# First full version of the two-layer graph kernel: hand-scheduled LSTM and batch-norm megakernel on five engines

A Trainium2 kernel in raw Bass, reviewed for correctness before it was run.

## The reference

~~~python
import numpy as np
import jax
import jax.numpy as jnp
def _softmax(x, axis=-1):
    return jax.nn.softmax(x, axis=axis)
def _gelu(x):
    return jax.nn.gelu(x, approximate=True)
def _silu(x):
    return jax.nn.silu(x)
def _sigmoid(x):
    return jax.nn.sigmoid(x)
def _layernorm(x, axis=-1, eps=1e-05):
    m = jnp.mean(x, axis=axis, keepdims=True)
    v = jnp.var(x, axis=axis, keepdims=True)
    return (x - m) / jnp.sqrt(v + eps)
def _scatter_add(tgt, idx, src, axis=0):
    return tgt.at[idx].add(src)
def _segment_sum(src, seg, n):
    return jax.ops.segment_sum(src, seg, n)
kernel_name = 'mk_adj_resnorm_d2_adj_r2_fa58e3'
def setup_inputs(seed: int=0):
    np.random.seed(seed)
    _w = jnp.asarray
    def _rec_inputs():
        import jax
        import jax.numpy as jnp
        _gk = jax.random.key(seed)
        x = -0.000125 + 0.9999 * jax.random.normal(jax.random.fold_in(_gk, 1), (128, 128, 128), jnp.float32)
        _w = (1.0 + jnp.arange(128, dtype=jnp.float32)) ** (-0.5)
        _w = _w / _w.mean()
        _pij = jnp.clip(0.0625 * _w[:, None] * _w[None, :], 0.0, 1.0)
        _a = jax.random.uniform(jax.random.fold_in(_gk, 2), (128, 128)) < _pij
        _a = jnp.logical_or(_a, jnp.swapaxes(_a, -1, -2))
        _a = jnp.logical_or(_a, jnp.eye(128, dtype=bool))
        _af = _a.astype(jnp.float32)
        _af = _af * jax.random.uniform(jax.random.fold_in(_gk, 3), (128, 128), jnp.float32, 0.05, 0.000488281)
        adj = _af
        return (x, adj)
    x, adj = _rec_inputs()
    def _L0_gnn_setup():
        import jax, jax.numpy as jnp
        import numpy as np
        B, T, D, H = (64, 1024, 128, 128)
        MAX_SKIP = 4
        def _lstm_last(Wih, Whh, bih, bhh, xs):
            N, _, Hd = xs.shape
            bias = bih + bhh
            def step(carry, x_t):
                h, c = carry
                g = x_t @ Wih.T + h @ Whh.T + bias
                i, f, gg, o = jnp.split(g, 4, axis=-1)
                c = jax.nn.sigmoid(f) * c + jax.nn.sigmoid(i) * jnp.tanh(gg)
                h = jax.nn.sigmoid(o) * jnp.tanh(c)
                return ((h, c), None)
            init = (jnp.zeros((N, Hd), xs.dtype), jnp.zeros((N, Hd), xs.dtype))
            (h_last, _), _ = jax.lax.scan(step, init, jnp.swapaxes(xs, 0, 1))
            return h_last
        key = jax.random.key(seed)
        ks = jax.random.split(key, 8)
        s = 0.05
        x = jax.random.normal(ks[0], (B, T, D), jnp.float32)
        adj = jax.random.uniform(ks[1], (T, T), jnp.float32) / T
        Wg0 = jax.random.normal(ks[2], (D, H), jnp.float32) * s
        bg0 = jnp.zeros((H,), jnp.float32)
        Wg1 = jax.random.normal(ks[3], (H, H), jnp.float32) * s
        bg1 = jnp.zeros((H,), jnp.float32)
        Wih = jax.random.normal(ks[4], (MAX_SKIP, 4 * H, H), jnp.float32) * s
        Whh = jax.random.normal(ks[5], (MAX_SKIP, 4 * H, H), jnp.float32) * s
        bih = jax.random.normal(ks[6], (MAX_SKIP, 4 * H), jnp.float32) * s
        bhh = jax.random.normal(ks[7], (MAX_SKIP, 4 * H), jnp.float32) * s
        return dict(x=x, adj=adj, Wg0=Wg0, bg0=bg0, Wg1=Wg1, bg1=bg1, Wih=Wih, Whh=Whh, bih=bih, bhh=bhh)
    _L0_gnn_all = _L0_gnn_setup()
    _L0_gnn_in = {k: v for k, v in _L0_gnn_all.items() if k in ('Wg0', 'bg0', 'Wg1', 'bg1', 'Wih', 'Whh', 'bih', 'bhh')}
    del _L0_gnn_all
    def _L1_gnn_setup():
        import jax, jax.numpy as jnp
        import numpy as np
        EPS = 1e-05
        def _batchnorm(x, gamma, beta):
            mu = jnp.mean(x, axis=0)
            var = jnp.var(x, axis=0)
            return (x - mu) * jax.lax.rsqrt(var + EPS) * gamma + beta
        key = jax.random.key(seed)
        ks = jax.random.split(key, 4)
        b, n, d, h, o = (32, 1024, 128, 256, 128)
        features = jax.random.normal(ks[0], (b, n, d), dtype=jnp.float32)
        A = jax.random.uniform(ks[1], (n, n), dtype=jnp.float32)
        lim1 = float(np.sqrt(6.0 / (d + h)))
        W1 = jax.random.uniform(ks[2], (h, d), minval=-lim1, maxval=lim1, dtype=jnp.float32)
        b1 = jnp.zeros((h,), jnp.float32)
        lim2 = float(np.sqrt(6.0 / (h + o)))
        W2 = jax.random.uniform(ks[3], (o, h), minval=-lim2, maxval=lim2, dtype=jnp.float32)
        b2 = jnp.zeros((o,), jnp.float32)
        g1 = jnp.ones((h,), jnp.float32)
        be1 = jnp.zeros((h,), jnp.float32)
        g2 = jnp.ones((o,), jnp.float32)
        be2 = jnp.zeros((o,), jnp.float32)
        return {'features': features, 'A': A, 'W1': W1, 'b1': b1, 'g1': g1, 'be1': be1, 'W2': W2, 'b2': b2, 'g2': g2, 'be2': be2}
    _L1_gnn_all = _L1_gnn_setup()
    _L1_gnn_in = {k: v for k, v in _L1_gnn_all.items() if k in ('W1', 'b1', 'g1', 'be1', 'W2', 'b2', 'g2', 'be2')}
    del _L1_gnn_all
    return {'x': x, 'adj': adj, 'L0_gnn_Wg0': _L0_gnn_in['Wg0'], 'L0_gnn_bg0': _L0_gnn_in['bg0'], 'L0_gnn_Wg1': _L0_gnn_in['Wg1'], 'L0_gnn_bg1': _L0_gnn_in['bg1'], 'L0_gnn_Wih': _L0_gnn_in['Wih'], 'L0_gnn_Whh': _L0_gnn_in['Whh'], 'L0_gnn_bih': _L0_gnn_in['bih'], 'L0_gnn_bhh': _L0_gnn_in['bhh'], 'L1_gnn_W1': _L1_gnn_in['W1'], 'L1_gnn_b1': _L1_gnn_in['b1'], 'L1_gnn_g1': _L1_gnn_in['g1'], 'L1_gnn_be1': _L1_gnn_in['be1'], 'L1_gnn_W2': _L1_gnn_in['W2'], 'L1_gnn_b2': _L1_gnn_in['b2'], 'L1_gnn_g2': _L1_gnn_in['g2'], 'L1_gnn_be2': _L1_gnn_in['be2']}
def reference(x, adj, L0_gnn_Wg0, L0_gnn_bg0, L0_gnn_Wg1, L0_gnn_bg1, L0_gnn_Wih, L0_gnn_Whh, L0_gnn_bih, L0_gnn_bhh, L1_gnn_W1, L1_gnn_b1, L1_gnn_g1, L1_gnn_be1, L1_gnn_W2, L1_gnn_b2, L1_gnn_g2, L1_gnn_be2):
    import jax
    import jax.numpy as jnp
    def _L0_gnn_ref(x, adj, Wg0, bg0, Wg1, bg1, Wih, Whh, bih, bhh):
        import jax, jax.numpy as jnp
        import numpy as np
        B, T, D, H = (64, 1024, 128, 128)
        MAX_SKIP = 4
        def _lstm_last(Wih, Whh, bih, bhh, xs):
            N, _, Hd = xs.shape
            bias = bih + bhh
            def step(carry, x_t):
                h, c = carry
                g = x_t @ Wih.T + h @ Whh.T + bias
                i, f, gg, o = jnp.split(g, 4, axis=-1)
                c = jax.nn.sigmoid(f) * c + jax.nn.sigmoid(i) * jnp.tanh(gg)
                h = jax.nn.sigmoid(o) * jnp.tanh(c)
                return ((h, c), None)
            init = (jnp.zeros((N, Hd), xs.dtype), jnp.zeros((N, Hd), xs.dtype))
            (h_last, _), _ = jax.lax.scan(step, init, jnp.swapaxes(xs, 0, 1))
            return h_last
        h = jax.nn.relu(jnp.einsum('ts,bsh->bth', adj, x @ Wg0 + bg0))
        h = jax.nn.relu(jnp.einsum('ts,bsh->bth', adj, h @ Wg1 + bg1))
        Bv, Tv, Hd = h.shape
        for p in range(1, MAX_SKIP + 1):
            nw = Tv // p
            wins = h[:, :nw * p, :].reshape(Bv * nw, p, Hd)
            last = _lstm_last(Wih[p - 1], Whh[p - 1], bih[p - 1], bhh[p - 1], wins)
            idx = jnp.arange(nw) * p + (p - 1)
            h = h.at[:, idx, :].set(last.reshape(Bv, nw, Hd))
        return h
    def _L1_gnn_ref(features, A, W1, b1, g1, be1, W2, b2, g2, be2):
        import jax, jax.numpy as jnp
        import numpy as np
        EPS = 1e-05
        def _batchnorm(x, gamma, beta):
            mu = jnp.mean(x, axis=0)
            var = jnp.var(x, axis=0)
            return (x - mu) * jax.lax.rsqrt(var + EPS) * gamma + beta
        b, n, d = features.shape
        A_norm = A + jnp.eye(n, dtype=A.dtype)
        deg = jnp.sum(A_norm, axis=0) + jnp.sum(A_norm, axis=1) - jnp.diagonal(A_norm)
        dinv = jax.lax.rsqrt(deg)
        A_hat = A_norm * dinv[:, None] * dinv[None, :]
        agg = jnp.einsum('nm,bmd->bnd', A_hat, features)
        x = agg.reshape(-1, d)
        h = jax.nn.relu(_batchnorm(x @ W1.T + b1, g1, be1))
        out = h @ W2.T + b2
        out = _batchnorm(out, g2, be2)
        return out.reshape(b, n, -1)
    x = _layernorm(x + _L0_gnn_ref(x, adj, L0_gnn_Wg0, L0_gnn_bg0, L0_gnn_Wg1, L0_gnn_bg1, L0_gnn_Wih, L0_gnn_Whh, L0_gnn_bih, L0_gnn_bhh), axis=-1)
    x = _layernorm(x + _L1_gnn_ref(x, adj, L1_gnn_W1, L1_gnn_b1, L1_gnn_g1, L1_gnn_be1, L1_gnn_W2, L1_gnn_b2, L1_gnn_g2, L1_gnn_be2), axis=-1)
    return x
_drawn_inputs = setup_inputs
def setup_inputs(seed=0):
    import zlib
    import numpy as np
    out = dict(_drawn_inputs(seed))
    spreads = {'L0_gnn_bg0': (0.0, 0.8),
     'L0_gnn_bg1': (0.0, 0.8),
     'L1_gnn_b1': (0.0, 0.8),
     'L1_gnn_g1': (1.0, 0.2),
     'L1_gnn_be1': (0.0, 0.1),
     'L1_gnn_b2': (0.0, 0.8),
     'L1_gnn_g2': (1.0, 0.2),
     'L1_gnn_be2': (0.0, 0.1)}
    factors = {'L0_gnn_Wg0': 8.0,
     'L0_gnn_Wg1': 8.0,
     'L0_gnn_Wih': 7.17,
     'L0_gnn_Whh': 8.0,
     'L0_gnn_bih': 2.795,
     'L0_gnn_bhh': 2.813}
    for name, (base, spread) in spreads.items():
        noise = np.random.default_rng([zlib.crc32(name.encode()), seed]).standard_normal(out[name].shape)
        drawn = base * np.exp(spread * noise) if base else spread * noise
        out[name] = jnp.asarray(drawn.astype(out[name].dtype))
    for name, factor in factors.items():
        out[name] = (out[name] * factor).astype(out[name].dtype)
    return out
~~~

## The kernel

A first version; none has passed the check yet.

The kernel runs both residual layers on one core, with batches in groups of eight and two groups in flight. The first layer is two graph mixes and four windowed LSTM passes, with fp16 high/low weight and state pairs standing in for fp32. Pre-activations of the second layer stay in SBUF in `z`, so each batch norm gathers its statistics in one sweep and is applied in the next. Every cross-engine dependency is an explicit semaphore; for the semaphores in `S` the target is derived from `count_signals()`.

~~~python
from contextlib import ExitStack
import numpy as np
import concourse.bass as bass
from concourse import mybir
F32 = mybir.dt.float32
F16 = mybir.dt.float16
ALU = mybir.AluOpType
ACT = mybir.ActivationFunctionType
P = 128
BANK = 512
EPS = 1e-5
GB = 8
SKIPS = (2, 3, 4)
W_SCALE = 2.0 ** 6
H_SCALE = 2.0 ** 14
GATES_FIRST = ("i", "g", "o")
GATES_NEXT = ("i", "g", "f", "o")
GATE_AT = {"i": 0, "f": 1, "g": 2, "o": 3}
LSTM_JOBS = [("lstm", 1, c) for c in range(2)] + [("lstm", p, k) for p in SKIPS for k in range(p)]
JOBS = [("mix0",), ("lin0",), ("lin1",), ("mix1",)] + LSTM_JOBS + [("norm",), ("agg",), ("z1",)]
def gates_of(job):
    return GATES_FIRST if job[1] == 1 or job[2] == 0 else GATES_NEXT
def count_signals():
    total, at = {}, {}
    def signal(sem, key):
        total[sem] = total.get(sem, 0) + 1
        at[sem, key] = total[sem]
    for job in JOBS:
        kind = job[0]
        if kind == "lstm":
            for g in gates_of(job):
                signal("gates_full", (job, g))
                signal("gate_ready", (job, g))
            signal("tanh_cell", job)
            for what in ("input", "kept", "cell") if "f" in gates_of(job) else ("cell",):
                signal("cell_part", (job, what))
            for what in ("h", "high", "low"):
                signal("hidden", (job, what))
            continue
        for n in range(4 if kind == "z1" else 2):
            signal("product_full", (job, n))
        if kind in ("mix0", "lin0", "mix1", "agg"):
            for n in range(2):
                signal("evacuated", (job, n))
        if kind in ("lin0", "lin1"):
            for n in range(2):
                signal("biased", (job, n))
        if kind == "norm":
            for n in range(2):
                signal("residual", n)
            for n in range(1, 4):
                signal("moments", n)
            signal("rstd", 0)
            signal("normed", 0)
        if kind == "z1":
            for n in range(4):
                signal("z_stored", n)
            signal("z_stats", "bn")
            signal("z_stats", "kept")
    return total, at
def gnn_lstm_kernel(nc, x, adj, adjT, w0, b0_rep, w1, b1_rep, wih1, b_ih, b_hh, wr, gw1, gw2, vec1, vec2, out):
    NB = x.shape[0] * GB
    HALVES = x.shape[0]
    GROUPS = HALVES // 2
    HW = GB * P
    CHUNKS = HALVES * 2
    PER, AT = count_signals()
    x1_dram = nc.dram_tensor("x1_kept", [HALVES, P, HW], F32, kind="Internal").ap()
    with ExitStack() as ctx:
        def sb(name, shape, dt=F32):
            return ctx.enter_context(nc.sbuf_tensor(name, shape, dt))
        def sem(name):
            return ctx.enter_context(nc.semaphore(name))
        adj_sb = sb("adj_sb", [P, P])
        adjT_sb = sb("adjT_sb", [P, P])
        ahatT = sb("ahatT", [P, P])
        ident = sb("ident", [P, P])
        ident16 = sb("ident16", [P, P], F16)
        w0_sb = sb("w0_sb", [P, P])
        w1_sb = sb("w1_sb", [P, P])
        bias0 = sb("bias0", [P, P])
        bias1 = sb("bias1", [P, P])
        wih1_sb = sb("wih1_sb", [P, 3, P])
        w_hi = sb("w_hi", [P, len(SKIPS), 2, 4 * P], F16)
        w_lo = sb("w_lo", [P, len(SKIPS), 2, 4 * P], F16)
        lstm_bias = sb("lstm_bias", [P, 4, 4])
        bhh_sb = sb("bhh_sb", [P, 4, 4])
        gw1_sb = sb("gw1_sb", [P, 2, P])
        gw2_sb = sb("gw2_sb", [P, 2, P])
        v1_sb = sb("v1_sb", [P, 3, 2])
        v2_sb = sb("v2_sb", [P, 3])
        small = sb("small", [P, 16])
        neg_half = sb("neg_half", [P, GB])
        z = sb("z", [P, CHUNKS, 2, BANK])
        z_moments = sb("z_moments", [P, 2, CHUNKS, 6])
        def two(name, shape, dt=F32):
            return [sb(f"{name}{h}", shape, dt) for h in range(2)]
        xin = two("xin", [P, GB, P])
        buf1 = two("buf1", [P, 2, BANK])
        buf2 = two("buf2", [P, 2, BANK])
        h_hi = two("h_hi", [P, GB, P], F16)
        h_lo = two("h_lo", [P, GB, P], F16)
        s_hi = two("s_hi", [P, BANK], F16)
        s_lo = two("s_lo", [P, BANK], F16)
        gate_f = two("gate_f", [P, BANK])
        gate_o = two("gate_o", [P, BANK])
        cell = two("cell", [P, BANK])
        tcell = two("tcell", [P, BANK])
        bn = two("bn", [P, GB, 6])
        mv = two("mv", [P, GB, 2])
        veps = two("veps", [P, GB])
        rstd = two("rstd", [P, GB])
        zbn = two("zbn", [P, 2, 2, 6])
        gate_i = [buf1[h][:, 0, :] for h in range(2)]
        gate_g = [buf1[h][:, 1, :] for h in range(2)]
        acts = {"i": gate_i, "g": gate_g, "f": [t[:] for t in gate_f], "o": [t[:] for t in gate_o]}
        w_stage = z[:, 0:len(SKIPS), :, :]
        bank = [[ctx.enter_context(nc.psum_tensor(f"bank{h}{n}", [P, BANK], F32)) for n in range(4)]
                for h in range(2)]
        sem_loaded = sem("weights_loaded")
        sem_ident = sem("ident_ready")
        sem_setup = sem("setup_step")
        sem_degree = sem("degree_step")
        sem_setup_pe = sem("setup_product")
        sem_setup_pool = sem("setup_pow")
        sem_x = [sem(f"x_loaded{h}") for h in range(2)]
        sem_kept = [sem(f"x1_kept{h}") for h in range(2)]
        S = {name: [sem(f"{name}{h}") for h in range(2)] for name in PER}
        sem_bn1 = sem("bn1_step")
        sem_bn1_pow = sem("bn1_pow")
        r_ready = [sem(f"r_ready{h}") for h in range(2)]
        z2_full = [sem(f"z2_full{h}") for h in range(2)]
        z2_bn = [sem(f"z2_bn{h}") for h in range(2)]
        z2_kept = [sem(f"z2_kept{h}") for h in range(2)]
        sem_bn2 = sem("bn2_step")
        sem_bn2_pow = sem("bn2_pow")
        y_scaled = [sem(f"y_scaled{h}") for h in range(2)]
        z2_moments = [sem(f"z2_moments{h}") for h in range(2)]
        x1_back = [sem(f"x1_back{h}") for h in range(2)]
        y_full = [sem(f"y_full{h}") for h in range(2)]
        y_res = [sem(f"y_res{h}") for h in range(2)]
        y_mom = [sem(f"y_moments{h}") for h in range(2)]
        y_rstd = [sem(f"y_rstd{h}") for h in range(2)]
        y_norm = [sem(f"y_normed{h}") for h in range(2)]
        y_out = [sem(f"y_stored{h}") for h in range(2)]
        def wait(eng, name, h, g, key):
            eng.wait_ge(S[name][h], g * PER[name] + AT[name, key])
        def wait_last(eng, name, h, g):
            eng.wait_ge(S[name][h], g * PER[name])
        def order():
            return [(h, job) for job in JOBS for h in range(2)]
        LOADS = 14
        block = ctx.enter_context(nc.Block())
        @block.sync
        def _(sp):
            for h in range(2):
                sp.dma_start(xin[h][:].rearrange("p b d -> p (b d)"), x[h]).then_inc(sem_x[h], 16)
            for dst, src in (
                (adjT_sb[:], adjT), (adj_sb[:], adj), (w0_sb[:], w0), (bias0[:], b0_rep), (w1_sb[:], w1),
                (bias1[:], b1_rep), (wih1_sb[:], wih1), (lstm_bias[:], b_ih), (bhh_sb[:], b_hh),
                (w_stage, wr), (gw1_sb[:], gw1), (gw2_sb[:], gw2), (v1_sb[:], vec1), (v2_sb[:], vec2),
            ):
                sp.dma_start(dst, src).then_inc(sem_loaded, 16)
            def keep_x1(h, g):
                wait(sp, "normed", h, g, 0)
                sp.dma_start(x1_dram[bass.ds(2 * g + h, 1)].rearrange("o p n -> p (o n)"),
                             buf2[h][:].rearrange("p a b -> p (a b)")).then_inc(sem_kept[h], 16)
            with sp.Fori(0, GROUPS - 1) as g:
                for h in range(2):
                    wait(sp, "residual", h, g, 1)
                    sp.dma_start(xin[h][:].rearrange("p b d -> p (b d)"),
                                 x[bass.ds(2 * g + 2 + h, 1)].rearrange("o p n -> p (o n)")).then_inc(sem_x[h], 16)
                for h in range(2):
                    keep_x1(h, g)
            for h in range(2):
                keep_x1(h, GROUPS - 1)
            for h in range(2):
                sp.wait_ge(sem_kept[h], 16 * GROUPS)
            for h in range(2):
                sp.dma_start(xin[h][:].rearrange("p b d -> p (b d)"), x1_dram[h]).then_inc(x1_back[h], 16)
            def store(h, g):
                sp.wait_ge(y_norm[h], g + 1)
                sp.dma_start(out[bass.ds(2 * g + h, 1)].rearrange("o p n -> p (o n)"),
                             buf2[h][:].rearrange("p a b -> p (a b)")).then_inc(y_out[h], 16)
            with sp.Fori(0, GROUPS - 1) as g:
                for h in range(2):
                    sp.wait_ge(y_res[h], 2 * g + 2)
                    sp.dma_start(xin[h][:].rearrange("p b d -> p (b d)"),
                                 x1_dram[bass.ds(2 * g + 2 + h, 1)].rearrange("o p n -> p (o n)")
                                 ).then_inc(x1_back[h], 16)
                    store(h, g)
            for h in range(2):
                store(h, GROUPS - 1)
            for h in range(2):
                sp.wait_ge(y_out[h], 16 * GROUPS)
        @block.gpsimd
        def _(pool):
            nc.gpsimd.memset(ident[:], 0.0).then_inc(sem_ident, 1)
            nc.gpsimd.memset(neg_half[:], -0.5).then_inc(sem_ident, 1)
            pool.wait_ge(sem_ident, 2)
            nc.gpsimd.affine_select(out=ident[:], in_=ident[:], compare_op=ALU.not_equal, fill=1.0, base=0,
                                    pattern=[[-1, P]], channel_multiplier=1).then_inc(sem_ident, 1)
            pool.wait_ge(sem_setup, 2)
            nc.gpsimd.tensor_tensor(small[:, 3:4], small[:, 2:3], neg_half[:, 0:1], ALU.pow).then_inc(sem_setup_pool, 1)
            with pool.Fori(0, GROUPS) as g:
                for h in range(2):
                    wait(pool, "moments", h, g, 3)
                    nc.gpsimd.tensor_tensor(rstd[h][:], veps[h][:], neg_half[:], ALU.pow).then_inc(S["rstd"][h], 1)
            pool.wait_ge(sem_bn1, 2)
            nc.gpsimd.tensor_tensor(small[:, 6:8], small[:, 4:6], neg_half[:, 0:2], ALU.pow).then_inc(sem_bn1_pow, 1)
            pool.wait_ge(sem_bn2, 2)
            nc.gpsimd.tensor_tensor(small[:, 13:14], small[:, 12:13], neg_half[:, 0:1], ALU.pow).then_inc(sem_bn2_pow, 1)
            with pool.Fori(0, GROUPS) as g:
                for h in range(2):
                    pool.wait_ge(y_mom[h], 3 * g + 3)
                    nc.gpsimd.tensor_tensor(rstd[h][:], veps[h][:], neg_half[:], ALU.pow).then_inc(y_rstd[h], 1)
        def window(t, p, k):
            nw = P // p
            return t[:, :, k:k + p * (nw - 1) + 1:p]
        def lstm_bank(job, n):
            return (n + 3) % 4 if job == ("lstm", 1, 1) else n
        @block.tensor
        def _(pe):
            mm = nc.tensor.matmul
            pe.wait_ge(sem_loaded, 16 * LOADS)
            pe.wait_ge(sem_ident, 3)
            pe.wait_ge(sem_setup, 3)
            mm(bank[0][0][:, 0:P], bias0[:], adjT_sb[:], start=True, stop=True).then_inc(sem_setup_pe, 1)
            mm(bank[0][1][:, 0:P], adj_sb[:], buf2[0][:, 0, 0:P], start=True, stop=True).then_inc(sem_setup_pe, 1)
            pe.wait_ge(sem_setup, 6)
            def mix(h, job, g, banks, lhs, rhs, ready):
                for n in range(2):
                    ready(n)
                    for b in range(4 * n, 4 * n + 4):
                        last = mm(bank[h][banks[n]][:, (b % 4) * P:(b % 4 + 1) * P], lhs(b), rhs,
                                  start=True, stop=True)
                    last.then_inc(S["product_full"][h], 1)
            def emit(h, job, g):
                b1 = buf1[h][:].rearrange("p a (b n) -> p (a b) n", n=P)
                b2 = buf2[h][:].rearrange("p a (b n) -> p (a b) n", n=P)
                kind = job[0]
                if kind == "mix0":
                    pe.wait_ge(sem_x[h], 16 * g + 16)
                    wait_last(pe, "z_stored", h, g)
                    wait_last(pe, "z_stats", h, g)
                    mix(h, job, g, (0, 1), lambda b: xin[h][:, b, :], adjT_sb[:], lambda n: None)
                elif kind == "lin0":
                    for n in range(2):
                        wait(pe, "evacuated", h, g, (("mix0",), n))
                        mm(bank[h][2 + n][:], w0_sb[:], buf1[h][:, n, :], start=True, stop=True
                           ).then_inc(S["product_full"][h], 1)
                elif kind == "lin1":
                    mix(h, job, g, (0, 1), lambda b: b2[:, b, :], w1_sb[:],
                        lambda n: wait(pe, "evacuated", h, g, (("lin0",), n)))
                elif kind == "mix1":
                    mix(h, job, g, (2, 3), lambda b: b1[:, b, :], adjT_sb[:],
                        lambda n: wait(pe, "biased", h, g, (("lin1",), n)))
                elif kind == "lstm" and job[1] == 1:
                    c = job[2]
                    wait(pe, "evacuated", h, g, (("mix1",), c))
                    for n, gate in enumerate(GATES_FIRST):
                        if c == 1 and n > 0:
                            wait(pe, "gate_ready", h, g, (("lstm", 1, 0), GATES_FIRST[n - 1]))
                        mm(bank[h][lstm_bank(job, n)][:], wih1_sb[:, n, :], buf2[h][:, c, :], start=True, stop=True
                           ).then_inc(S["gates_full"][h], 1)
                elif kind == "lstm":
                    lstm_gates(h, job, g)
                elif kind == "norm":
                    wait(pe, "hidden", h, g, (LSTM_JOBS[-1], "low"))
                    for n in range(2):
                        for b in range(4 * n, 4 * n + 4):
                            to = bank[h][n][:, (b % 4) * P:(b % 4 + 1) * P]
                            mm(to, h_hi[h][:, b, :], ident16[:], start=True, stop=False)
                            last = mm(to, h_lo[h][:, b, :], ident16[:], start=False, stop=True)
                        last.then_inc(S["product_full"][h], 1)
                elif kind == "agg":
                    mix(h, job, g, (2, 3), lambda b: b2[:, b, :], ahatT[:],
                        lambda n: wait(pe, "normed", h, g, 0) if n == 0 else None)
                elif kind == "z1":
                    for c in range(2):
                        wait(pe, "evacuated", h, g, (("agg",), c))
                        for j in range(2):
                            mm(bank[h][2 * c + j][:], gw1_sb[:, j, :], buf1[h][:, c, :], start=True, stop=True
                               ).then_inc(S["product_full"][h], 1)
            def lstm_gates(h, job, g):
                _, p, k = job
                s, n_cols = p - SKIPS[0], GB * (P // p)
                prev = LSTM_JOBS[LSTM_JOBS.index(job) - 1]
                gates = gates_of(job)
                def part(gate, m, hi, lo, start, stop):
                    n = gates.index(gate)
                    to = bank[h][n][:, 0:n_cols].rearrange("p (b w) -> p b w", b=GB)
                    at = slice(GATE_AT[gate] * P, (GATE_AT[gate] + 1) * P)
                    mm(to, w_hi[:, s, m, at], hi, start=start, stop=False)
                    mm(to, w_hi[:, s, m, at], lo, start=False, stop=False)
                    return mm(to, w_lo[:, s, m, at], hi, start=False, stop=stop)
                xh, xl = window(h_hi[h], p, k), window(h_lo[h], p, k)
                if k == 0:
                    wait(pe, "hidden", h, g, (prev, "low"))
                    for gate in gates:
                        part(gate, 0, xh, xl, True, True).then_inc(S["gates_full"][h], 1)
                    return
                for gate in gates:
                    n = gates.index(gate)
                    if n < len(gates_of(prev)):
                        wait(pe, "gate_ready", h, g, (prev, gates_of(prev)[n]))
                    part(gate, 0, xh, xl, True, False)
                sh = s_hi[h][:, 0:n_cols].rearrange("p (b w) -> p b w", b=GB)
                sl = s_lo[h][:, 0:n_cols].rearrange("p (b w) -> p b w", b=GB)
                wait(pe, "hidden", h, g, (prev, "low"))
                for gate in gates:
                    part(gate, 1, sh, sl, False, True).then_inc(S["gates_full"][h], 1)
            with pe.Fori(0, GROUPS) as g:
                for h, job in order():
                    emit(h, job, g)
            with pe.Fori(0, CHUNKS // 2) as c:
                for h in range(2):
                    pe.wait_ge(z2_kept[h], c)
                    pe.wait_ge(z2_bn[h], c)
                    pe.wait_ge(r_ready[h], 2 * c + 2)
                    for j in range(2):
                        last = mm(bank[h][0][:], gw2_sb[:, j, :],
                                  z[:, bass.ds(2 * c + h, 1), j, :].rearrange("p o n -> p (o n)"),
                                  start=(j == 0), stop=(j == 1))
                    last.then_inc(z2_full[h], 1)
            with pe.Fori(0, GROUPS) as g:
                for h in range(2):
                    pe.wait_ge(y_res[h], 2 * g)
                    for n in range(2):
                        pe.wait_ge(y_scaled[h], 2 * g + n + 1)
                        for b in range(4):
                            last = nc.tensor.transpose(bank[h][n][:, b * P:(b + 1) * P],
                                                       buf1[h][:, n, b * P:(b + 1) * P], ident[:])
                        last.then_inc(y_full[h], 1)
        @block.scalar
        def _(act):
            activation = nc.scalar.activation
            act.wait_ge(sem_setup, 6)
            def emit(h, job, g):
                kind = job[0]
                if kind in ("mix0", "agg"):
                    for n in range(2):
                        wait(act, "product_full", h, g, (job, n))
                        src = bank[h][n if kind == "mix0" else 2 + n]
                        activation(buf1[h][:, n, :], src[:], ACT.Copy).then_inc(S["evacuated"][h], 1)
                elif kind == "lin0":
                    for n in range(2):
                        wait(act, "biased", h, g, (job, n))
                        activation(buf2[h][:, n, :], buf2[h][:, n, :], ACT.Relu).then_inc(S["evacuated"][h], 1)
                elif kind == "mix1":
                    for n in range(2):
                        wait(act, "product_full", h, g, (job, n))
                        activation(buf2[h][:, n, :], bank[h][2 + n][:], ACT.Relu).then_inc(S["evacuated"][h], 1)
                elif kind == "lstm":
                    _, p, k = job
                    n_cols = BANK if p == 1 else GB * (P // p)
                    scale = 1.0 if p == 1 else 1.0 / (W_SCALE * H_SCALE)
                    for n, gate in enumerate(gates_of(job)):
                        wait(act, "gates_full", h, g, (job, gate))
                        if gate == "o" and job == ("lstm", 1, 1):
                            wait(act, "hidden", h, g, (("lstm", 1, 0), "h"))
                        activation(acts[gate][h][:, 0:n_cols], bank[h][lstm_bank(job, n)][:, 0:n_cols],
                                   ACT.Tanh if gate == "g" else ACT.Sigmoid,
                                   bias=lstm_bias[:, p - 1, GATE_AT[gate]:GATE_AT[gate] + 1],
                                   scale=scale).then_inc(S["gate_ready"][h], 1)
                    wait(act, "cell_part", h, g, (job, "cell"))
                    activation(tcell[h][:, 0:n_cols], cell[h][:, 0:n_cols], ACT.Tanh).then_inc(S["tanh_cell"][h], 1)
                elif kind == "z1":
                    for n in range(4):
                        c, j = n // 2, n % 2
                        wait(act, "product_full", h, g, (job, n))
                        activation(z[:, bass.ds(4 * g + 2 * h + c, 1), j, :].rearrange("p o n -> p (o n)"),
                                   bank[h][n][:], ACT.Identity, bias=v1_sb[:, 0, j:j + 1]
                                   ).then_inc(S["z_stored"][h], 1)
            with act.Fori(0, GROUPS) as g:
                for h, job in order():
                    emit(h, job, g)
            for h in range(2):
                wait_last(act, "z_stored", h, GROUPS)
            act.wait_ge(sem_bn1, 5)
            with act.Fori(0, CHUNKS // 2) as c:
                for h in range(2):
                    for j in range(2):
                        at = z[:, bass.ds(2 * c + h, 1), j, :].rearrange("p o n -> p (o n)")
                        activation(at, at, ACT.Relu, bias=small[:, 10 + j:11 + j], scale=small[:, 8 + j:9 + j]
                                   ).then_inc(r_ready[h], 1)
            act.wait_ge(sem_bn2, 5)
            with act.Fori(0, GROUPS) as g:
                for h in range(2):
                    act.wait_ge(y_full[h], 2 * g)
                    for n in range(2):
                        activation(buf1[h][:, n, :],
                                   z[:, bass.ds(4 * g + 2 * h + n, 1), 0, :].rearrange("p o n -> p (o n)"),
                                   ACT.Identity, bias=small[:, 2:3], scale=small[:, 1:2]
                                   ).then_inc(y_scaled[h], 1)
        @block.vector
        def _(dve):
            ve = nc.vector
            dve.wait_ge(sem_loaded, 16 * LOADS)
            dve.wait_ge(sem_ident, 3)
            ve.tensor_copy(ident16[:], ident[:])
            ve.tensor_tensor(buf1[0][:, 0, 0:P], adj_sb[:], ident[:], ALU.mult)
            ve.tensor_tensor(buf1[0][:, 0, P:2 * P], adj_sb[:], adjT_sb[:], ALU.add)
            ve.tensor_tensor(adj_sb[:], adj_sb[:], ident[:], ALU.add).then_inc(sem_setup, 1)
            dve.wait_ge(sem_setup, 1)
            ve.tensor_tensor(buf1[0][:, 1, 0:P], buf1[0][:, 0, P:2 * P], buf1[0][:, 0, 0:P], ALU.subtract
                             ).then_inc(sem_degree, 1)
            dve.wait_ge(sem_degree, 1)
            ve.reduce_sum(small[:, 1:2], buf1[0][:, 1, 0:P], mybir.AxisListType.X).then_inc(sem_degree, 1)
            dve.wait_ge(sem_degree, 2)
            ve.tensor_scalar_add(small[:, 2:3], small[:, 1:2], 1.0).then_inc(sem_setup, 1)
            dve.wait_ge(sem_setup_pool, 1)
            ve.tensor_scalar(buf2[0][:, 0, 0:P], ident[:], small[:, 3:4], None, ALU.mult).then_inc(sem_setup, 1)
            ve.tensor_scalar(w_hi[:], w_stage, W_SCALE, None, ALU.mult).then_inc(sem_setup, 1)
            dve.wait_ge(sem_setup, 4)
            for s in range(3):
                for m in range(2):
                    ve.scalar_tensor_tensor(out=w_lo[:, s, m, :], in0=w_stage[:, s, m, :], scalar=W_SCALE,
                                            in1=w_hi[:, s, m, :], op0=ALU.mult, op1=ALU.subtract)
            ve.tensor_tensor(lstm_bias[:], lstm_bias[:], bhh_sb[:], ALU.add).then_inc(sem_setup, 1)
            dve.wait_ge(sem_setup_pe, 2)
            ve.tensor_copy(bias0[:], bank[0][0][:, 0:P])
            ve.tensor_scalar(ahatT[:], bank[0][1][:, 0:P], small[:, 3:4], None, ALU.mult).then_inc(sem_setup, 1)
            def over4(t):
                return t[:].unsqueeze(1).broadcast_to([P, 4, P])
            def emit(h, job, g):
                kind = job[0]
                b1 = buf1[h][:].rearrange("p a (b n) -> p (a b) n", n=P)
                b2 = buf2[h][:].rearrange("p a (b n) -> p (a b) n", n=P)
                if kind in ("lin0", "lin1"):
                    dst, base, bias = (b2, 2, bias0) if kind == "lin0" else (b1, 0, bias1)
                    if kind == "lin0":
                        dve.wait_ge(sem_kept[h], 16 * g)
                    for n in range(2):
                        wait(dve, "product_full", h, g, (job, n))
                        ve.tensor_tensor(dst[:, 4 * n:4 * n + 4, :],
                                         bank[h][base + n][:].rearrange("p (b n) -> p b n", n=P),
                                         over4(bias), ALU.add).then_inc(S["biased"][h], 1)
                elif kind == "lstm":
                    lstm_state(h, job, g)
                elif kind == "norm":
                    for n in range(2):
                        wait(dve, "product_full", h, g, (job, n))
                        ve.scalar_tensor_tensor(out=buf1[h][:, n, :], in0=bank[h][n][:], scalar=1.0 / H_SCALE,
                                                in1=xin[h][:, 4 * n:4 * n + 4, :].rearrange("p b d -> p (b d)"),
                                                op0=ALU.mult, op1=ALU.add).then_inc(S["residual"][h], 1)
                    row_moments(h, buf1[h], lambda n: wait(dve, "residual", h, g, n), S["moments"][h],
                                lambda n: wait(dve, "moments", h, g, n))
                    wait(dve, "rstd", h, g, 0)
                    normalize(h, buf1[h], buf2[h], S["normed"][h])
                elif kind == "z1":
                    for n in range(4):
                        c, j = n // 2, n % 2
                        wait(dve, "product_full", h, g, (job, n))
                        last = ve.bn_stats(zbn[h][:, j, c, :], bank[h][n][:])
                    last.then_inc(S["z_stats"][h], 1)
                    wait(dve, "z_stats", h, g, "bn")
                    ve.tensor_copy(z_moments[:, :, bass.ds(4 * g + 2 * h, 2), :], zbn[h][:]
                                   ).then_inc(S["z_stats"][h], 1)
            def by_batch(t):
                return t[:].rearrange("p a (b n) -> p (a b) n", n=P)
            def row_moments(h, rows, wait_rows, moments, wait_moments):
                for b in range(GB):
                    if b % 4 == 0:
                        wait_rows(b // 4)
                    last = ve.bn_stats(bn[h][:, b, :], by_batch(rows)[:, b, :])
                last.then_inc(moments, 1)
                wait_moments(1)
                for b in range(GB):
                    last = ve.bn_aggr(mv[h][:, b, :], bn[h][:, b, :])
                last.then_inc(moments, 1)
                wait_moments(2)
                ve.tensor_scalar_add(veps[h][:], mv[h][:, :, 1], EPS).then_inc(moments, 1)
            def normalize(h, rows, to, normed):
                for b in range(GB):
                    last = ve.tensor_scalar(by_batch(to)[:, b, :], by_batch(rows)[:, b, :], mv[h][:, b, 0:1],
                                            rstd[h][:, b:b + 1], ALU.subtract, ALU.mult)
                last.then_inc(normed, 1)
            def lstm_state(h, job, g):
                _, p, k = job
                n_cols = BANK if p == 1 else GB * (P // p)
                i, gg, f, o = (acts[n][h][:, 0:n_cols] for n in ("i", "g", "f", "o"))
                c, tc = cell[h][:, 0:n_cols], tcell[h][:, 0:n_cols]
                part, hid = S["cell_part"][h], S["hidden"][h]
                wait(dve, "gate_ready", h, g, (job, "g"))
                if k == 0 or p == 1:
                    ve.tensor_tensor(c, i, gg, ALU.mult).then_inc(part, 1)
                else:
                    ve.tensor_tensor(i, i, gg, ALU.mult).then_inc(part, 1)
                    wait(dve, "gate_ready", h, g, (job, "f"))
                    ve.tensor_tensor(c, c, f, ALU.mult).then_inc(part, 1)
                    wait(dve, "cell_part", h, g, (job, "kept"))
                    ve.tensor_tensor(c, c, i, ALU.add).then_inc(part, 1)
                wait(dve, "tanh_cell", h, g, job)
                ve.scalar_tensor_tensor(out=f, in0=o, scalar=H_SCALE, in1=tc, op0=ALU.mult, op1=ALU.mult
                                        ).then_inc(hid, 1)
                if p == 1:
                    hi = h_hi[h][:, 4 * k:4 * k + 4, :].rearrange("p b t -> p (b t)")
                    lo = h_lo[h][:, 4 * k:4 * k + 4, :].rearrange("p b t -> p (b t)")
                    src = f
                elif k < p - 1:
                    hi, lo, src = s_hi[h][:, 0:n_cols], s_lo[h][:, 0:n_cols], f
                else:
                    hi, lo = window(h_hi[h], p, k), window(h_lo[h], p, k)
                    src = f.rearrange("p (b w) -> p b w", b=GB)
                wait(dve, "hidden", h, g, (job, "h"))
                ve.tensor_copy(hi, src).then_inc(hid, 1)
                wait(dve, "hidden", h, g, (job, "high"))
                ve.tensor_tensor(lo, src, hi, ALU.subtract).then_inc(hid, 1)
            with dve.Fori(0, GROUPS) as g:
                for h, job in order():
                    emit(h, job, g)
            for h in range(2):
                wait_last(dve, "z_stats", h, GROUPS)
            for j in range(2):
                last = ve.bn_aggr(mv[0][:, j, :], z_moments[:, j, :, :].rearrange("p c s -> p (c s)"))
            last.then_inc(sem_bn1, 1)
            dve.wait_ge(sem_bn1, 1)
            ve.tensor_tensor(small[:, 14:16], mv[0][:, 0:2, 0], v1_sb[:, 0, :], ALU.add)
            ve.tensor_scalar_add(small[:, 4:6], mv[0][:, 0:2, 1], EPS).then_inc(sem_bn1, 1)
            dve.wait_ge(sem_bn1_pow, 1)
            ve.tensor_tensor(small[:, 8:10], small[:, 6:8], v1_sb[:, 1, :], ALU.mult).then_inc(sem_bn1, 1)
            dve.wait_ge(sem_bn1, 3)
            ve.tensor_tensor(small[:, 14:16], small[:, 14:16], small[:, 8:10], ALU.mult).then_inc(sem_bn1, 1)
            dve.wait_ge(sem_bn1, 4)
            ve.tensor_tensor(small[:, 10:12], v1_sb[:, 2, :], small[:, 14:16], ALU.subtract).then_inc(sem_bn1, 1)
            with dve.Fori(0, CHUNKS // 2) as c:
                for h in range(2):
                    dve.wait_ge(z2_full[h], c + 1)
                    ve.bn_stats(zbn[h][:, 0, 0, :], bank[h][0][:]).then_inc(z2_bn[h], 1)
                    ve.tensor_scalar(z[:, bass.ds(2 * c + h, 1), 0, :].rearrange("p o n -> p (o n)"),
                                     bank[h][0][:], v2_sb[:, 0:1], None, ALU.add).then_inc(z2_kept[h], 1)
                    dve.wait_ge(z2_bn[h], c + 1)
                    ve.tensor_copy(z_moments[:, 0, bass.ds(2 * c + h, 1), :].rearrange("p o s -> p (o s)"),
                                   zbn[h][:, 0, 0, :]).then_inc(z2_moments[h], 1)
            for h in range(2):
                dve.wait_ge(z2_moments[h], CHUNKS // 2)
                dve.wait_ge(z2_kept[h], CHUNKS // 2)
            ve.bn_aggr(mv[0][:, 0, :], z_moments[:, 0, :, :].rearrange("p c s -> p (c s)")).then_inc(sem_bn2, 1)
            dve.wait_ge(sem_bn2, 1)
            ve.tensor_tensor(small[:, 14:15], mv[0][:, 0, 0:1], v2_sb[:, 0:1], ALU.add)
            ve.tensor_scalar_add(small[:, 12:13], mv[0][:, 0, 1:2], EPS).then_inc(sem_bn2, 1)
            dve.wait_ge(sem_bn2_pow, 1)
            ve.tensor_tensor(small[:, 1:2], small[:, 13:14], v2_sb[:, 1:2], ALU.mult).then_inc(sem_bn2, 1)
            dve.wait_ge(sem_bn2, 3)
            ve.tensor_tensor(small[:, 15:16], small[:, 14:15], small[:, 1:2], ALU.mult).then_inc(sem_bn2, 1)
            dve.wait_ge(sem_bn2, 4)
            ve.tensor_tensor(small[:, 2:3], v2_sb[:, 2:3], small[:, 15:16], ALU.subtract).then_inc(sem_bn2, 1)
            with dve.Fori(0, GROUPS) as g:
                for h in range(2):
                    dve.wait_ge(x1_back[h], 16 * g + 16)
                    dve.wait_ge(y_out[h], 16 * g)
                    for n in range(2):
                        dve.wait_ge(y_full[h], 2 * g + n + 1)
                        ve.tensor_tensor(buf2[h][:, n, :], bank[h][n][:],
                                         xin[h][:, 4 * n:4 * n + 4, :].rearrange("p b d -> p (b d)"), ALU.add
                                         ).then_inc(y_res[h], 1)
                    row_moments(h, buf2[h], lambda n: dve.wait_ge(y_res[h], 2 * g + n + 1), y_mom[h],
                                lambda n: dve.wait_ge(y_mom[h], 3 * g + n))
                    dve.wait_ge(y_rstd[h], g + 1)
                    normalize(h, buf2[h], buf2[h], y_norm[h])
        return nc
INPUTS = ("x", "adj", "adjT", "w0", "b0_rep", "w1", "b1_rep", "wih1", "b_ih", "b_hh", "wr", "gw1", "gw2",
          "vec1", "vec2")
def kernel(**inputs):
    import concourse.bacc as bacc
    from concourse.bass_utils import run_bass_kernel_spmd
    a = {k: np.asarray(v) for k, v in inputs.items()}
    x = a["x"]
    nb = x.shape[0]
    wih, whh = a["L0_gnn_Wih"], a["L0_gnn_Whh"]
    laid = {
        "x": x.reshape(nb // GB, GB, P, P).transpose(0, 2, 1, 3).reshape(nb // GB, P, GB * P),
        "adj": a["adj"],
        "adjT": a["adj"].T,
        "w0": a["L0_gnn_Wg0"],
        "b0_rep": np.broadcast_to(a["L0_gnn_bg0"][None, :], (P, P)),
        "w1": a["L0_gnn_Wg1"],
        "b1_rep": np.broadcast_to(a["L0_gnn_bg1"][None, :], (P, P)),
        "wih1": np.stack([wih[0, GATE_AT[n] * P:(GATE_AT[n] + 1) * P].T for n in GATES_FIRST], axis=1),
        "b_ih": a["L0_gnn_bih"].reshape(4, 4, P).transpose(2, 0, 1),
        "b_hh": a["L0_gnn_bhh"].reshape(4, 4, P).transpose(2, 0, 1),
        "wr": np.stack([wih[1:], whh[1:]], axis=1).transpose(3, 0, 1, 2),
        "gw1": a["L1_gnn_W1"].reshape(2, P, P).transpose(2, 0, 1),
        "gw2": a["L1_gnn_W2"].reshape(P, 2, P).transpose(2, 1, 0),
        "vec1": np.stack([a[f"L1_gnn_{n}"].reshape(2, P).T for n in ("b1", "g1", "be1")], axis=1),
        "vec2": np.stack([a[f"L1_gnn_{n}"] for n in ("b2", "g2", "be2")], axis=1),
    }
    nc = bacc.Bacc("TRN2", target_bir_lowering=False, num_devices=1)
    arrays, args = {}, []
    for name in INPUTS:
        arrays[f"in_{name}"] = np.ascontiguousarray(laid[name])
        args.append(nc.dram_tensor(f"in_{name}", arrays[f"in_{name}"].shape, F32, kind="ExternalInput").ap())
    out = nc.dram_tensor("out", (nb // GB, P, GB * P), F32, kind="ExternalOutput").ap()
    gnn_lstm_kernel(nc, *args, out)
    result = run_bass_kernel_spmd(nc, [arrays], core_ids=[0]).results[0]["out"]
    return result.reshape(nb // GB, P, GB, P).transpose(0, 2, 1, 3).reshape(nb, P, P)
~~~

## The check

The check is the build for the chip, then a run in the instruction-level simulator with its race detector on. The run must end, and the outputs must be finite and agree with the reference within bounds. The ways it can end:

A. it passes
B. a data race: two accesses to the same memory (SBUF, PSUM or DRAM) that nothing orders, a PSUM bank conflict among them
C. a semaphore race: a wait that different increments can meet, or an increment or clear that is not ordered with a wait and can change what the wait sees
D. deadlock or hang: instructions wait on each other for ever, whether the build finds the cycle, the simulator stops, or the run times out
E. NaN or inf turns up in an output or on the way
F. wrong values: finite, but they differ from the reference by more than the check allows
G. a read of memory that was never written or still holds another tile's data, or an access out of bounds
H. the build refuses the kernel: no space, an operand or instruction that the hardware rules do not allow, or a check of the builder such as low-precision accumulation
I. the chip stops the program with an error

## The review, before the run

**Space.** `z` takes 128 KiB per partition. Everything together is about 207,200 bytes, under the roughly 212,990 usable. The eight `bank` tensors fill PSUM exactly. About 68 semaphores are used.

**Setup.** `sem_setup` reaches 6, all from DVE. PE waits for 3, then 6, and ACT waits for 6. DVE never waits for 6 itself, but it first reads `bias0` after `product_full` of lin0, which PE signals after that wait. `w_stage` aliases `z`, and ACT's first write to `z` follows `sem_setup` 6. The degree formula gives rowsum + colsum − A_ii + 1, which is right. `ahatT[m,n]` comes out as A_hat[n,m].

**Counts.** Each name in `PER` has one incrementing engine, and its order matches `JOBS`. `gates_full` is 3+3+7+11+15 = 39 per trip and half. `product_full` is 16. DMA semaphores (`sem_x`, `sem_kept`, `x1_back`, `y_out`) have one transfer in flight each, and `sem_loaded` is waited for at its full 224.

**LSTM banks.**
- `lstm_bank` puts the second chunk on banks 3, 0, 1. Bank 3 is covered by `evacuated(mix1,1)`; banks 0 and 1 by `gate_ready` of i and g.
- For k>0, bank n waits for the previous job's gate n. Bank 3 after a three-gate job was already released by an earlier `hidden ... "low"`.
- `gate_f` doubles as the h scratch. ACT rewrites it only after PE has waited for `low`.
- `gate_o` has its own wait in job (1,1).
- `s_hi` and the `h_hi` windows are rewritten only after every gate has been read.
- Only one accumulation group is open per bank, so `start=True` destroys no partial sum.

**Same-engine hazards.** DVE read-after-write pairs on `cell`, `i`, `f`, `bn`, `mv`, `small` and `zbn` each have a wait between them.

**Buffers across phases.** `buf2` is guarded by `sem_kept` and later by `x1_back`/`y_out`. `xin` is reloaded after `residual` 1 or `y_res`. `rstd` and `veps` alternate with Pool correctly. All engines walk the same (job, half) order, and no wait points forward, so no cycle appears.

**Numerics.** |h|·2^14 ≤ 16384 fits fp16, and the 2^-20 scale undoes both factors. Three fp16 products keep about 22 bits. Windows for p=3 cover 42 steps and leave the two trailing rows alone, as the reference does. Batch-norm folding with `b1` and `b2` is right.

**The doubtful place: z1.** PE fills `bank[h][n]` and signals `product_full`. Two engines then read the same whole bank on that one signal:
- ACT: `wait(act, "product_full", h, g, (job, n))`, then the `ACT.Identity` activation from `bank[h][n][:]` into `z`.
- DVE: `wait(dve, "product_full", h, g, (job, n))`, then `ve.bn_stats(zbn[h][:, j, c, :], bank[h][n][:])`.

Neither waits for the other. `z_stored` and `z_stats` are joined only later, by PE at the next `mix0`. That makes 4 banks × 2 halves × 8 trips = 64 unordered pairs covering all four quadrants. Both engines start on the same increment, so they overlap in time as well.

As data this is harmless, since both only read. The Trainium skill's "PSUM — Partial Sum Buffer" page, however, counts ScalarE-read against VectorE-read on one bank and quadrant as a collision, with wrong data and an error status. A detector that follows that rule stops here on the first trip. The second sweep does not have this shape: `bn_stats` and the `z2_kept` copy of `bank[h][0]` both run on DVE. Every other bank has one reader, ordered against PE.

**Remaining doubts.** The detector may check only pairs that include a write, in which case the version probably passes. `ALU.pow` on GpSimd, flat 192-wide `bn_aggr` input and register-valued waits rest on the builder accepting them.

The least trusted place is the pair of z1 readers.

A 0.28, B 0.53, C 0.02, D 0.03, E 0.01, F 0.04, G 0.01, H 0.07, I 0.01

Forecast: B

## The result

The version failed with a data race.

~~~text
PsumBankConflict: PSUM bank conflict (core 0): Activation READ(bank00) and the earlier DVE READ(bank00) both use PSUM bank 0, partitions 0-31, and nothing orders them: the earlier instruction is DVE instruction #193 and engine Activation is only synchronized with DVE instructions through #192. Two engines may not access one 2048-byte PSUM bank within the same 32-partition quadrant at the same time, reads included and whether or not their bytes overlap (here partitions 0-127 on DVE and 0-127 on Activation): the bank is one single-ported RAM per partition and the hardware does not arbitrate. On trn2 the NEFF runs to completion and NRT reports TRAINIUM_NC_ERROR_TYPE_PSUM_COLLISION (NRT_EXEC_COMPLETED_WITH_ERR, code 1004), a colliding read can return corrupted data and a colliding Activation or DVE write is mostly dropped; measured for every pairing of a PE write, an Activation read or write and a DVE read or write in one block, clean across quadrants and across banks. Order the two with a semaphore wait, or put them on different banks. (neuron-cc's scheduler fences such pairs, in a pass concourse does not run; Tile serializes the accesses to each PSUM bank.)
Prior Instruction I-1993 : DVE BNStats wait:S[product_full0]>=R[DVE_tmp_1990] out=[dt.float32@zbn0_set:[[24, 128], [1, 6]]] in=[dt.float32@bank00_set:[[512, 128], [1, 512]]] 
Current Instruction I-1342 : ACT Activation out=[dt.float32@z_set:R[Activation_tmp_1340][[32768, 128], [1, 512]]] in=[dt.float32@bank00_set:[[512, 128], [1, 512]], dt.float32@v1_sb_set:[[6, 128], [1, 1]], 1, 0] func=ActivationFunctionType.Identity  update:S[z_stored0]++1
~~~

## The repair

A later version passed the same check. Against the failing version:

~~~diff
--- before.py
+++ after.py
@@ -48,7 +48,7 @@
         if kind == "norm":
             for n in range(2):
                 signal("residual", n)
-            for n in range(1, 4):
+            for n in range(1, 5):
                 signal("moments", n)
             signal("rstd", 0)
             signal("normed", 0)
@@ -107,7 +107,8 @@
         cell = two("cell", [P, BANK])
         tcell = two("tcell", [P, BANK])
         bn = two("bn", [P, GB, 6])
-        mv = two("mv", [P, GB, 2])
+        comb = two("comb", [P, 3, GB])
+        mv = sb("mv", [P, 2, 2])
         veps = two("veps", [P, GB])
         rstd = two("rstd", [P, GB])
         zbn = two("zbn", [P, 2, 2, 6])
@@ -204,7 +205,7 @@
             nc.gpsimd.tensor_tensor(small[:, 3:4], small[:, 2:3], neg_half[:, 0:1], ALU.pow).then_inc(sem_setup_pool, 1)
             with pool.Fori(0, GROUPS) as g:
                 for h in range(2):
-                    wait(pool, "moments", h, g, 3)
+                    wait(pool, "moments", h, g, 4)
                     nc.gpsimd.tensor_tensor(rstd[h][:], veps[h][:], neg_half[:], ALU.pow).then_inc(S["rstd"][h], 1)
             pool.wait_ge(sem_bn1, 2)
             nc.gpsimd.tensor_tensor(small[:, 6:8], small[:, 4:6], neg_half[:, 0:2], ALU.pow).then_inc(sem_bn1_pow, 1)
@@ -212,7 +213,7 @@
             nc.gpsimd.tensor_tensor(small[:, 13:14], small[:, 12:13], neg_half[:, 0:1], ALU.pow).then_inc(sem_bn2_pow, 1)
             with pool.Fori(0, GROUPS) as g:
                 for h in range(2):
-                    pool.wait_ge(y_mom[h], 3 * g + 3)
+                    pool.wait_ge(y_mom[h], 4 * g + 4)
                     nc.gpsimd.tensor_tensor(rstd[h][:], veps[h][:], neg_half[:], ALU.pow).then_inc(y_rstd[h], 1)
         def window(t, p, k):
             nw = P // p
@@ -451,7 +452,7 @@
                 elif kind == "z1":
                     for n in range(4):
                         c, j = n // 2, n % 2
-                        wait(dve, "product_full", h, g, (job, n))
+                        wait(dve, "z_stored", h, g, n)
                         last = ve.bn_stats(zbn[h][:, j, c, :], bank[h][n][:])
                     last.then_inc(S["z_stats"][h], 1)
                     wait(dve, "z_stats", h, g, "bn")
@@ -466,14 +467,21 @@
                     last = ve.bn_stats(bn[h][:, b, :], by_batch(rows)[:, b, :])
                 last.then_inc(moments, 1)
                 wait_moments(1)
-                for b in range(GB):
-                    last = ve.bn_aggr(mv[h][:, b, :], bn[h][:, b, :])
-                last.then_inc(moments, 1)
+                mean_e, m2_e, mean_o, m2_o = (bn[h][:, :, n] for n in (1, 2, 4, 5))
+                apart, m2, mean = (comb[h][:, n, :] for n in range(3))
+                ve.tensor_tensor(apart, mean_e, mean_o, ALU.subtract)
+                ve.scalar_tensor_tensor(out=m2, in0=m2_e, scalar=P * EPS, in1=m2_o, op0=ALU.add, op1=ALU.add)
+                ve.tensor_tensor(mean, mean_e, mean_o, ALU.add).then_inc(moments, 1)
                 wait_moments(2)
-                ve.tensor_scalar_add(veps[h][:], mv[h][:, :, 1], EPS).then_inc(moments, 1)
+                ve.tensor_scalar(mean, mean, 0.5, None, ALU.mult)
+                ve.scalar_tensor_tensor(out=apart, in0=apart, scalar=0.25, in1=apart, op0=ALU.mult, op1=ALU.mult
+                                        ).then_inc(moments, 1)
+                wait_moments(3)
+                ve.scalar_tensor_tensor(out=veps[h][:], in0=m2, scalar=1.0 / P, in1=apart, op0=ALU.mult,
+                                        op1=ALU.add).then_inc(moments, 1)
             def normalize(h, rows, to, normed):
                 for b in range(GB):
-                    last = ve.tensor_scalar(by_batch(to)[:, b, :], by_batch(rows)[:, b, :], mv[h][:, b, 0:1],
+                    last = ve.tensor_scalar(by_batch(to)[:, b, :], by_batch(rows)[:, b, :], comb[h][:, 2, b:b + 1],
                                             rstd[h][:, b:b + 1], ALU.subtract, ALU.mult)
                 last.then_inc(normed, 1)
             def lstm_state(h, job, g):
@@ -513,11 +521,11 @@
             for h in range(2):
                 wait_last(dve, "z_stats", h, GROUPS)
             for j in range(2):
-                last = ve.bn_aggr(mv[0][:, j, :], z_moments[:, j, :, :].rearrange("p c s -> p (c s)"))
+                last = ve.bn_aggr(mv[:, j, :], z_moments[:, j, :, :].rearrange("p c s -> p (c s)"))
             last.then_inc(sem_bn1, 1)
             dve.wait_ge(sem_bn1, 1)
-            ve.tensor_tensor(small[:, 14:16], mv[0][:, 0:2, 0], v1_sb[:, 0, :], ALU.add)
-            ve.tensor_scalar_add(small[:, 4:6], mv[0][:, 0:2, 1], EPS).then_inc(sem_bn1, 1)
+            ve.tensor_tensor(small[:, 14:16], mv[:, 0:2, 0], v1_sb[:, 0, :], ALU.add)
+            ve.tensor_scalar_add(small[:, 4:6], mv[:, 0:2, 1], EPS).then_inc(sem_bn1, 1)
             dve.wait_ge(sem_bn1_pow, 1)
             ve.tensor_tensor(small[:, 8:10], small[:, 6:8], v1_sb[:, 1, :], ALU.mult).then_inc(sem_bn1, 1)
             dve.wait_ge(sem_bn1, 3)
@@ -536,10 +544,10 @@
             for h in range(2):
                 dve.wait_ge(z2_moments[h], CHUNKS // 2)
                 dve.wait_ge(z2_kept[h], CHUNKS // 2)
-            ve.bn_aggr(mv[0][:, 0, :], z_moments[:, 0, :, :].rearrange("p c s -> p (c s)")).then_inc(sem_bn2, 1)
+            ve.bn_aggr(mv[:, 0, :], z_moments[:, 0, :, :].rearrange("p c s -> p (c s)")).then_inc(sem_bn2, 1)
             dve.wait_ge(sem_bn2, 1)
-            ve.tensor_tensor(small[:, 14:15], mv[0][:, 0, 0:1], v2_sb[:, 0:1], ALU.add)
-            ve.tensor_scalar_add(small[:, 12:13], mv[0][:, 0, 1:2], EPS).then_inc(sem_bn2, 1)
+            ve.tensor_tensor(small[:, 14:15], mv[:, 0, 0:1], v2_sb[:, 0:1], ALU.add)
+            ve.tensor_scalar_add(small[:, 12:13], mv[:, 0, 1:2], EPS).then_inc(sem_bn2, 1)
             dve.wait_ge(sem_bn2_pow, 1)
             ve.tensor_tensor(small[:, 1:2], small[:, 13:14], v2_sb[:, 1:2], ALU.mult).then_inc(sem_bn2, 1)
             dve.wait_ge(sem_bn2, 3)
@@ -556,7 +564,7 @@
                                          xin[h][:, 4 * n:4 * n + 4, :].rearrange("p b d -> p (b d)"), ALU.add
                                          ).then_inc(y_res[h], 1)
                     row_moments(h, buf2[h], lambda n: dve.wait_ge(y_res[h], 2 * g + n + 1), y_mom[h],
-                                lambda n: dve.wait_ge(y_mom[h], 3 * g + n))
+                                lambda n: dve.wait_ge(y_mom[h], 4 * g + n))
                     dve.wait_ge(y_rstd[h], g + 1)
                     normalize(h, buf2[h], buf2[h], y_norm[h])
         return nc
~~~

## Which parts matter

Each of these was run through the same check:

- only the part of the repair at lines 51 to 51 (from `for n in range(1, 4):`) of the failing version: failed with a data race, as before
- only the part of the repair at lines 215 to 215 (from `pool.wait_ge(y_mom[h], 3 * g + 3)`) of the failing version: failed with a data race, as before
- the repair without its part at lines 215 to 215 (from `pool.wait_ge(y_mom[h], 3 * g + 3)`) of the failing version: failed with a data race ("RaceCondition: Single-core race (core 0) / READ(veps0) without proper synchronization with prior op WRITE(veps0) which is DVE instruction #1567, but this READ is only synchronized with DVE instructions through #1566. / Prior Instruction I-2145 : DVE TensorScalarPtr wait:S[y_moments0]>=R[DVE_tmp_2142] out=[dt.float32@veps0_set:[[8, 128], [1, 8]]] in=[dt.float32@comb0_set+8:[[24, 128], [1, 8]], 0.0078125, dt.float32@comb0_set:[[24, 128], [1, 8]]] op0=AluOpType.mult reverse0=False op1=AluOpType.add reverse1=False apply_transpose=False is_tensor_scalar_addr=")
- the repair without its part at lines 454 to 476 (from `wait(dve, "product_full", h, g, (job, n))`) of the failing version: was refused by the build ("IndexError: too many indices for AP: access pattern is 2-dimensional, but 3 were indexed /   line 397, in gnn_lstm_kernel: @block.vector /   line 513, in _: emit(h, job, g)")
- the repair without its part at lines 516 to 520 (from `last = ve.bn_aggr(mv[0][:, j, :], z_moments[:, j, :, :].rearrange("p c`) of the failing version: was refused by the build ("IndexError: too many indices for AP: access pattern is 2-dimensional, but 3 were indexed /   line 603, in kernel: gnn_lstm_kernel(nc, *args, out) /   line 397, in gnn_lstm_kernel: @block.vector")
- the repair without its part at lines 539 to 559 (from `ve.bn_aggr(mv[0][:, 0, :], z_moments[:, 0, :, :].rearrange("p c s -> p`) of the failing version: was refused by the build ("IndexError: too many indices for AP: access pattern is 2-dimensional, but 3 were indexed /   line 603, in kernel: gnn_lstm_kernel(nc, *args, out) /   line 397, in gnn_lstm_kernel: @block.vector")

## Why

**The fault.** In job `z1` PE fills `bank[h][n]` and raises `product_full`. Two engines then read the whole bank on that one increment.

- ACT: `wait(act, "product_full", h, g, (job, n))`, then the `ACT.Identity` activation into `z`.
- DVE: `wait(dve, "product_full", h, g, (job, n))`, then `last = ve.bn_stats(zbn[h][:, j, c, :], bank[h][n][:])`.

Nothing joins the two until PE waits for `z_stored` and `z_stats` at the next `mix0` or, after the last trip, until ACT waits for `sem_bn1`. The bytes are only read, but both reads use the same bank in all four quadrants.

**The message, counted out.** The DVE instruction numbers can be reproduced from the code.

- Setup issues 18 instructions.
- `lin0` and `lin1` issue 8.
- The LSTM jobs issue 112: 16 for p=1, 24 for the k=0 jobs, and 72 for the six k>0 jobs.
- `norm` issues 27 per half: 2 residual, 8 `bn_stats`, 8 `bn_aggr`, 1 `veps`, 8 normalize. Both halves make 54.

The sum is 192. So #193 is the first `bn_stats` of `z1`, half 0, n=0, in the first trip, which reads `bank00`.

"Through #192" fits as well. #192 is the last normalize instruction of half 1. It raises `normed1`, which PE waits for before the half-1 `agg` products. ACT waits for those products just before `z1` of half 0. ACT therefore knows of #192, and no wait tells it of #193.

**What removes it.** The cure is one line: DVE now waits with `wait(dve, "z_stored", h, g, n)`. `z_stored` is raised by the activation that reads bank n, so the DVE read follows the ACT read. That activation itself waited for `product_full`, so the PE write is still ordered before DVE. ACT's `z1` waits do not depend on DVE's `z1` work, so no cycle is added. This orders the two accesses for real and does not merely quiet the detector. The price is that the two reads of one bank no longer overlap.

**What the part runs show.** Restoring only the old Pool wait `3 * g + 3` gives a race on `veps0`, with the prior write at DVE instruction #1567. With the repaired code the count up to there is:

- setup 18;
- eight trips of 178, which makes 1424;
- bn1 7;
- second sweep 96;
- bn2 6;
- then the sixteenth instruction of half 0 in the first trip of the last loop, which is the `veps` write.

The total is 1567. All eight trips of `z1` were therefore issued with no bank conflict reported. That race belongs to the repair's own fourth `moments` increment: a wait for three is met by the instruction before the `veps` write, #1566.

**What has nothing to do with it.** The rest of the repair replaces the per-row `bn_aggr` with combined even and odd moments in `comb`, raises the `moments` count from 3 to 4, and makes `mv` one tensor. Several of these edits depend on one another. The three refused runs fail with "IndexError" because old `mv[h]` or `mv[0]` indexing meets the new single tensor, so they say nothing about the race. The changes at lines 51 and 215, each alone, left the data race.

**Not settled.** The `z_stored` line alone was not run. It should remove the conflict. Whether the old `bn_aggr` path would then have passed the rest of the check is not shown; the failing run had issued it for both halves in the first trip without complaint.

## On a chip

Yes, wherever the two reads overlap in time: the Trainium skill's page "PSUM — Partial Sum Buffer" reports a ScalarE read against a VectorE read of one bank and quadrant raising `PSUM_COLLISION` in every measured execute, mostly with wrong data for the colliding readers. Here that could put wrong values into `z` or into the batch-norm statistics, and the run would end with status 1004. Overlap is likely because one increment releases both readers, but no chip run of this kernel is shown.

## The review in hindsight

The forecast was B, and the named cause is the one the tool reported. The deciding step was to list both consumers of `product_full` in `z1` and find that "Neither waits for the other." The review did not stop at the harmless data; it treated read against read as a bank conflict.

Its place and time hold too: "A detector that follows that rule stops here on the first trip" matches the count that makes #193 the first `bn_stats` of that trip. Its statement that the second sweep lacks this shape, since both readers of `bank[h][0]` run on DVE, agrees with the later version passing without any change to those reads.

The doubt that the detector "may check only pairs that include a write" is closed by the message, which says "reads included". "Both engines start on the same increment, so they overlap in time as well" was stronger than needed. The detector asks for an order between the two, and actual overlap is not shown.

## What to carry to other kernels

For each PSUM bank, list every reading engine as well as the writer, and require a wait between any two different engines on the same bank and quadrant, two reads included. When one producer semaphore releases two consumers of a bank, make the second consumer wait on the first one's completion. When a stage gains an increment, recheck the target of every wait on its semaphore: the run that kept `3 * g + 3` against four increments raced on `veps0`.
